# A change to a kernel

A Trainium2 kernel in raw Bass. Each change is traced through the code before it is run; then its result is given, and at the end why.

## The inputs

From the reference program:

~~~python
kernel_name = 'mk_adaln_d1_jaxref_r8_4c51af'
~~~

The reference program's inputs, by name, type and shape:

~~~text
L0_attn_x: float32 [1, 2048, 256]
L0_attn_in_proj_w: float32 [1160, 256]
L0_attn_conv_w: float32 [640, 4]
L0_attn_conv_b: float32 [640]
L0_attn_dt_bias: float32 [8]
L0_attn_A_log: float32 [8]
L0_attn_D: float32 [8]
L0_attn_norm_w: float32 [512]
L0_attn_out_proj_w: float32 [256, 512]
L0_ffn_router_w: float32 [256, 64]
L0_ffn_router_bias: float32 [64]
L0_ffn_wg: float32 [64, 256, 64]
L0_ffn_wu: float32 [64, 256, 64]
L0_ffn_wd: float32 [64, 64, 256]
L0_ffn_swg: float32 [2, 256, 256]
L0_ffn_swu: float32 [2, 256, 256]
L0_ffn_swd: float32 [2, 256, 256]
L0_c: float32 [1, 256]
L0_wmod: float32 [256, 1536]
~~~

## The kernel

This version passes the check below. Parts that the changes do not touch are left out, as marked.

~~~python
from contextlib import ExitStack
import concourse.bass as bass
from concourse import mybir
F32 = mybir.dt.float32
I32 = mybir.dt.int32
U32 = mybir.dt.uint32
ALU = mybir.AluOpType
ACT = mybir.ActivationFunctionType
AX = mybir.AxisListType
P = 128
S = 2048
H = 256
KH = H // P
EI = 512
KE = EI // P
NH, HP, N = 8, 64, 64
# ... lines 17 to 20 left out
G2 = 2
GT = G2 * P
GROUPS = S // GT
TILES = S // P
# ... lines 25 to 36 left out
    def __init__(self, sem, per, ahead=1):
        self.sem, self.per, self.ahead = sem, per, ahead
# ... lines 39 to 45 left out
def build(nc, x, w_in, conv, rows8, norm_w, w_out, w_router, rbias, w_gu, w_d, w_sgu, w_sd, cvec, w_mod, d_cols, out):
    with ExitStack() as ctx:
        def sb(name, shape, dt=F32):
            return ctx.enter_context(nc.sbuf_tensor(name, shape, dt))
        def sem(name):
            return ctx.enter_context(nc.semaphore(name))
        events = []
        def event(name, per, ahead=1):
            events.append(Event(sem(name), per, ahead))
            return events[-1]
        def dma_event(name, dmas=1):
            return Event(sem(name), 16 * dmas, ahead=0)
        expert_in = nc.dram_tensor("expert_in", (NE * REGION, H), F32).ap()
# ... lines 59 to 63 left out
        x_all = sb("x_all", [P, TILES, H])
# ... lines 65 to 72 left out
        run = sb("run", [P, NE])
# ... lines 74 to 116 left out
        r8 = part(2, NH)
# ... lines 118 to 121 left out
        before = part(P)
# ... lines 123 to 127 left out
        c_in = part(KH)
# ... lines 129 to 160 left out
        x1 = part(G2, H)
# ... lines 162 to 165 left out
        h2 = part(G2, H)
        h2T = part(KH, GT)
        h2s = part(G2, H)
# ... lines 169 to 184 left out
        wm = arena[:, mod_at:mod_at + KH * 6 * H].rearrange("p (k n) -> p k n", k=KH)
# ... lines 186 to 199 left out
        xsT = part(KH, QT * P)
        aT = part(QT * P, rows=FF)
        rows_at = top[0]
        xsb = [part(QT, H) for _ in range(2)]
        top[0] = rows_at
        pk_i = part(TILES * TOP, dt=I32)
        st_i = part(TILES * TOP, dt=I32)
        n_i = part(TILES * TOP, dt=I32)
        st_f = part(TILES * TOP)
        n_f = part(TILES * TOP)
        back = part(TILES * TOP)
        inlast = part(TILES * TOP)
        pos2 = part(TILES * TOP, dt=U32)
        top[0] = 0
        third = {"of": gu, "size": NE * KH * P}
        yg = [part(G2 * TOP, H, **third) for _ in range(2)]
# ... lines 216 to 221 stand in the diff
        s_csilu = sem("c_silu_ready")
        s_modp = sem("mod_in_psum")
# ... lines 224 to 230 stand in the diff
        rstd1_ready = event("rstd1_ready", 1)
        z1_ready = event("z1_ready", 2)
        z1T_done = event("z1T_done", 1)
        hT_ready = event("hT_ready", 2)
        convp_done = event("convp_done", 3)
        cin_ready = event("cin_ready", 3)
        dts_ready = event("dts_ready", 1)
        halo_saved = event("halo_saved", 1)
        tap_done = event("tap_done", CJ * (TAPS - 1))
        gatep_done = event("gatep_done", 2)
        xc_ready = event("xc_ready", 3)
        gs_ready = event("gs_ready", 2)
        dtx_ready = event("dtx_ready", 2)
        dte_ready = event("dte_ready", 2)
        dt_ready = event("dt_ready", 2)
        am_ready = event("am_ready", 2)
# ... lines 247 to 254 left out
        xdt_ready = event("xdt_ready", 2)
        xdd_ready = event("xdd_ready", 2)
        tap0_done = event("tap0_done", CJ)
        yd_done = event("yd_done", 2)
        yo_done = event("yo_done", 2)
        sn_done = event("sn_done", 2)
        smul_done = event("state_scaled", 2)
        state_ready = event("state_ready", 2)
        y1_done = event("y1_done", 2)
        y2_done = event("y2_done", 2)
        yf_done = event("yf_done", 2)
        ssq_ready = event("ssq_ready", 2)
        vy_ready = event("vy_ready", 1)
        rstdy_ready = event("rstdy_ready", 1)
        yT_done = event("yT_done", 2)
        yTs_ready = event("yTs_ready", 2)
# ... lines 271 to 276 stand in the diff
        rstd2_ready = event("rstd2_ready", 1)
        h2_step = event("h2_step", 4)
        h2_ready = event("h2_ready", 2)
        h2T_done = event("h2T_done", 1)
        h2T_ready = event("h2T_ready", 1)
        h2T_kept = event("h2T_kept", 1)
        lg_done = event("lg_done", 1)
        lgs_ready = event("lgs_ready", 1)
        lb_ready = event("lb_ready", 1)
        nm_ready = event("nm_ready", 1)
        el_ready = event("el_ready", 2)
        m8_ready = event("m8_ready", 2)
        ix_ready = event("ix_ready", 2)
        ixf_ready = event("ixf_ready", 1)
        oh_ready = event("oh_ready", 1)
        mask_ready = event("mask_ready", 1)
# ... lines 293 to 296 left out
        h2s_ready = event("h2_rows_copied", 1)
        run_ready = event("run_ready", 2)
        scattered = dma_event("scattered", G2 * TOP)
        rows_free = event("scattered_rows_free", 1)
# ... lines 301 to 305 left out
        s_fill = sem("padding_filled")
        s_wd = sem("down_loaded")
        s_wsh = sem("shared_loaded")
        s_zero = sem("zeros_ready")
# ... lines 310 to 336 left out
        def wait(eng, ev, g, k=None):
            count = ev.at(g, k)
            if not isinstance(count, int) or count > 0:
                eng.wait_ge(ev.sem, count)
        def wait_alone(eng, ev, g, k=None):
            eng.wait_ge(ev.sem, ev.at(g, k))
            eng.sem_inc(s_alone, 1)
        def staggered(eng, step):
            def at(i):
                step(*(g if 0 <= g < GROUPS else None for g in (i - 3, i - 2, i - 1, i, i + 1)))
            for i in range(-1, 3):
                at(i)
            with eng.Fori(3, GROUPS - 1) as i:
                step(i - 3, i - 2, i - 1, i, i + 1)
            for i in range(GROUPS - 1, GROUPS + 3):
                at(i)
        def tok(c):
            return slice(c * P, (c + 1) * P)
        @block.sync
# ... lines 356 to 372 stand in the diff
            with sp.Fori(0, GROUPS - 1) as g:
                wait(sp, scattered, g)
                sp.sem_inc(rows_free.sem, 1)
            L = GROUPS - 1
            wait(sp, gatep_done, L)
            wait(sp, halo_saved, L)
            wait(sp, xc_ready, L)
            sp.dma_start(wsh, w_sgu.rearrange("(k p) n -> p k n", p=P)).then_inc(s_wsh, 16)
            sp.dma_start(wsd, w_sd.rearrange("(k p) n -> p k n", p=P)).then_inc(s_wsh, 16)
            wait(sp, cw_steps, L)
            wait(sp, pos_ready, L)
            wait(sp, h2s_ready, L)
            wait(sp, run_ready, L)
            wait(sp, scattered, L)
            sp.dma_start(wd, w_d).then_inc(s_wd, 16)
            sp.wait_ge(s_tab, 1)
            def load(i, p):
                r = i * 2 + p
                rows = [sp.value_load(tab_i[0:1, bass.ds(r * QT + (XT + q), 1)], min_val=0, max_val=NE * REGION - P)
                        for q in range(2)]
                wait(sp, xsp_done, r - 2)
                for q in range(2):
                    sp.dma_start(xsb[p][:, q, :], expert_in[bass.ds(rows[q], P), :]).then_inc(xs_loaded[q][p].sem, 16)
            with sp.Fori(0, ROUNDS // 2) as i:
                for p in range(2):
                    load(i, p)
            with sp.Fori(0, GROUPS) as g:
                wait(sp, fin_ready, g)
                sp.dma_start(out[bass.ds(g * GT, GT), :].rearrange("(c p) d -> p c d", p=P), fin).then_inc(stored.sem, 16)
                wait(sp, stored, g)
                sp.sem_inc(fin_free.sem, 1)
        @block.gpsimd
        def _(pool):
# ... lines 406 to 409 left out
            pool_.memset(run[:], 0.0).then_inc(s_const, 1)
            pool_.memset(neg_half[:], -0.5).then_inc(s_const, 1)
            pool_.iota(iota_e[:], [[1, NE]], base=0, channel_multiplier=0,
                       allow_small_or_imprecise_dtypes=True).then_inc(s_const, 1)
            pool_.iota(iota8, [[0, 8], [1, NE]], base=0, channel_multiplier=0,
                       allow_small_or_imprecise_dtypes=True).then_inc(s_const, 1)
            pool.wait_ge(s_const, 6)
            pool_.affine_select(out=ident[:], in_=ident[:], compare_op=ALU.not_equal, fill=1.0, base=0,
                                pattern=[[-1, P]], channel_multiplier=1).then_inc(s_const, 1)
            pool_.affine_select(out=tri, in_=ones[:], compare_op=ALU.is_ge, fill=0.0, base=0,
                                pattern=[[1, P]], channel_multiplier=-1).then_inc(s_const, 1)
            pool_.affine_select(out=strict, in_=ones[:], compare_op=ALU.is_gt, fill=0.0, base=0,
                                pattern=[[-1, P]], channel_multiplier=1).then_inc(s_const, 1)
            pool_.affine_select(out=before, in_=ones[:], compare_op=ALU.is_gt, fill=0.0, base=0,
                                pattern=[[1, P]], channel_multiplier=-1).then_inc(s_const, 1)
# ... lines 425 to 434 stand in the diff
                pool_.tensor_tensor(rstd1, ve1, neg_half[:], ALU.pow).then_inc(rstd1_ready.sem, 1)
            def mix_inputs(g, c):
                wait(pool, dt_ready, g)
                if c:
                    wait(pool, seg_done, g, c)
                else:
                    wait(pool, seg_done, g - 1)
                pool_.tensor_tensor(am, bc(av[:, c, :], 2, P), bc(strict, 1, NH), ALU.mult).then_inc(am_ready.sem, 1)
            def mix_values(g, c):
                xs = xTs[:, c, :].rearrange("p (h d) -> p h d", d=HP)
                o = xdt[:, c, :].rearrange("p (h d) -> p h d", d=HP)
                wait(pool, xTs_ready, g, c + 1)
                wait(pool, yd_done, g - 1, c + 1)
                pool_.tensor_tensor(o, xs, bc(dt[:, c, :], 2, HP), ALU.mult).then_inc(xdt_ready.sem, 1)
                wait(pool, xdt_ready, g, c + 1)
# ... lines 450 to 454 left out
                wait(pool, y2_done, g, c + 1)
                wait(pool, gs_ready, g, c + 1)
                pool_.tensor_tensor(y[:, c, :], y[:, c, :], gs[:, c, :], ALU.mult).then_inc(yf_done.sem, 1)
            def rsqrt_rms(g):
                wait(pool, vy_ready, g)
                wait(pool, att_done, g - 1)
                pool_.tensor_tensor(rstdy, vy, neg_half[:], ALU.pow).then_inc(rstdy_ready.sem, 1)
            def rsqrt_route(g):
                wait(pool, ve2_ready, g)
                wait(pool, h2_step, g - 1)
                pool_.tensor_tensor(rstd2, ve2, neg_half[:], ALU.pow).then_inc(rstd2_ready.sem, 1)
            def count(g):
                wait(pool, rank_done, g)
                wait(pool, run_ready, g - 1)
                pool_.tensor_tensor(run[:], run[:], mask[:, 0, :], ALU.add).then_inc(run_ready.sem, 1)
                wait(pool, run_ready, g, 1)
                pool_.tensor_tensor(run[:], run[:], mask[:, 1, :], ALU.add).then_inc(run_ready.sem, 1)
            def scatter(g):
                wait_alone(pool, pos_ready, g)
                wait_alone(pool, h2s_ready, g)
                for c in range(G2):
                    for k in range(TOP):
                        j = c * TOP + k
                        pool_.indirect_dma_start(expert_in, bass.IndirectOffsetOnAxis(ap=pos[:, j:j + 1], axis=0),
                                                 h2s[:, c, :], None).then_inc(scattered.sem, 16)
            def step(s, q, r, g, f):
                if g is not None:
                    mix_inputs(g, 0)
                    mix_inputs(g, 1)
                if s is not None:
                    count(s)
                if f is not None:
                    rsqrt_front(f)
                if r is not None:
                    rsqrt_rms(r)
                if g is not None:
                    mix_values(g, 0)
# ... lines 492 to 497 stand in the diff
                    rsqrt_route(r)
                if g is not None:
                    gate(g, 1)
            staggered(pool, step)
            pool.wait_ge(s_tab, 1)
            wait(pool, scattered, GROUPS - 1)
            def load(i, p):
                r = i * 2 + p
                rows = [pool.value_load(tab_i[0:1, bass.ds(r * QT + (XT + q), 1)], min_val=0, max_val=NE * REGION - P)
                        for q in (2, 3)]
                wait_alone(pool, xsp_done, r - 2)
                for q in (2, 3):
                    pool.dma_start(xsb[p][:, q, :], expert_in[bass.ds(rows[q - 2], P), :]).then_inc(xs_loaded[q][p].sem, 16)
            with pool.Fori(0, ROUNDS // 2) as i:
                for p in range(2):
                    load(i, p)
            pool.wait_ge(s_sel, 11)
            for p in range(2):
                wait(pool, ys_stored[p], ROUNDS // 2 - 1)
            for g in range(GROUPS):
                for c in range(G2):
                    for k in range(TOP):
                        j = c * TOP + k
                        at = (g * G2 + c) * TOP + k
                        if g >= 2:
                            wait(pool, comb_ready, g - 2, j + 1)
                        pool_.indirect_dma_start(yg[g % 2][:, j, :], None, expert_out[:, :],
                                                 bass.IndirectOffsetOnAxis(ap=pos2[:, at:at + 1], axis=0))\
                             .then_inc(gathered[j][g % 2].sem, 16)
        @block.scalar
# ... lines 528 to 537 stand in the diff
                for k in range(KH):
                    sc.activation(hT[:, k, :], B6[:, k * GT:(k + 1) * GT], ACT.Identity, bias=col1[:, k:k + 1],
                                  scale=col1[:, KH + k:KH + k + 1]).then_inc(hT_ready.sem, 1)
            def taps0(f, js):
                for j in js:
                    wait(a, cin_ready, f, j // 2 + 1)
                    wait(a, xc_ready, f - 1)
                    sc.activation(acc[:, j, :], cin[:, j, 0:GT], ACT.Identity, bias=cvw[:, j, TAPS:TAPS + 1],
                                  scale=cvw[:, j, 0:1]).then_inc(tap0_done.sem, 1)
            def front_conv_in(f):
                wait(a, halo_saved, f - 1)
                for n, b in enumerate((B7, B6)):
                    wait(a, convp_done, f, n + 1)
                    sc.activation(cin[:, 2 * n:2 * n + 2, TAPS - 1:], b[:, :].rearrange("p (j t) -> p j t", j=2),
                                  ACT.Copy).then_inc(cin_ready.sem, 1)
                    taps0(f, (2 * n, 2 * n + 1))
                wait(a, convp_done, f, 3)
                wait(a, dtx_ready, f - 1)
                sc.activation(cin[:, 4, TAPS - 1:], B7[:, 0:GT], ACT.Copy).then_inc(cin_ready.sem, 1)
                sc.activation(dts, B7[:, GT:GT + G2 * NH].rearrange("p (c h) -> p c h", c=G2), ACT.Copy)\
                  .then_inc(dts_ready.sem, 1)
                taps0(f, (4,))
            def front_silu(f):
# ... lines 561 to 564 left out
                sc.activation(xc, acc[:, 0:KE, :], ACT.Silu).then_inc(xc_ready.sem, 1)
                sc.activation(BT, acc[0:N, KE, :], ACT.Silu).then_inc(xc_ready.sem, 1)
                sc.activation(CT, acc[N:P, KE, :], ACT.Silu).then_inc(xc_ready.sem, 1)
                for c, b in enumerate((B6, B7)):
                    wait(a, gatep_done, f, c + 1)
                    wait(a, yf_done, f - 1, c + 1)
                    sc.activation(gs[:, c, :], b[:, :], ACT.Silu).then_inc(gs_ready.sem, 1)
            def front_exp(f):
                wait(a, dtx_ready, f)
                sc.activation(lnp, nab, ACT.Exp).then_inc(dte_ready.sem, 1)
            def front_ln(f):
                wait(a, dte_ready, f, 1)
                sc.activation(lnp, lnp, ACT.Ln, bias=1.0).then_inc(dte_ready.sem, 1)
            def mix_small(g, c):
# ... lines 579 to 582 left out
                sc.activation(ed[:, c, :], B2[:, 0:3 * NH], ACT.Exp).then_inc(gb_ready.sem, 1)
                wait(a, gm_ready, g - 1, c + 1)
                wait(a, sn_done, g - 1, c + 1)
                sc.activation(gb[:, c, :], B2[:, P:2 * P + N], ACT.Copy).then_inc(gb_ready.sem, 1)
            def mix_xT(g, c):
                wait(a, xT_done, g, c + 1)
                wait(a, xdt_ready, g - 1, c + 1)
                sc.activation(xTs[:, c, :], B3[:, :], ACT.Copy).then_inc(xTs_ready.sem, 1)
            def mix_E(g, c):
                wait(a, seg_done, g, c + 1)
                wait(a, yd_done, g - 1, c + 1)
                sc.activation(E[c], wide[:, :].rearrange("p (h l) -> p h l", l=P), ACT.Exp).then_inc(E_ready.sem, 1)
            def mix_square(g, c):
                wait(a, yf_done, g, c + 1)
                wait(a, vy_ready, g - 1)
                if c:
                    wait(a, ssq_ready, g, c)
                else:
                    wait(a, ssq_ready, g - 1)
                sc.activation(junk, y[:, c, :], ACT.Square, accum_out=ssq[:, c:c + 1]).then_inc(ssq_ready.sem, 1)
            def mix_yT(g, c):
                wait(a, yT_done, g, c + 1)
                wait(a, op_done, g - 1, c + 1)
                sc.activation(yT[:, c, :], B3[:, :], ACT.Copy).then_inc(yTs_ready.sem, 1)
            def route_h2T(g):
                wait(a, lg_done, g - 1)
                wait(a, h2T_kept, g - 1)
                wait(a, h2T_done, g)
                sc.activation(h2T, B3[:, :].rearrange("p (k t) -> p k t", k=KH), ACT.Copy).then_inc(h2T_ready.sem, 1)
# ... lines 612 to 617 stand in the diff
                for c in range(G2):
                    sc.activation(el[:, c, :], lgs[:, c, :], ACT.Exp, bias=nm[:, c:c + 1]).then_inc(el_ready.sem, 1)
            def step(s, q, r, g, f):
                if g is not None:
                    mix_small(g, 0)
                    mix_xT(g, 0)
                    mix_E(g, 0)
                if r is not None:
                    mix_yT(r, 0)
                if g is not None:
                    mix_small(g, 1)
                if q is not None:
                    route_h2T(q)
                if g is not None:
                    mix_xT(g, 1)
                    mix_E(g, 1)
                if f is not None:
                    front_hT(f)
                if r is not None:
                    mix_yT(r, 1)
# ... lines 638 to 645 stand in the diff
                if f is not None:
                    front_ln(f)
                    front_silu(f)
                if g is not None:
                    mix_square(g, 1)
            staggered(a, step)
            def shared(g):
                for j in range(KS):
                    wait(a, shp_done, g, j + 1)
                    wait(a, hid_ready, g - 1, j + 1)
                    sc.activation(shg[:, j, :], up_bank[j][:, 0:GT], ACT.Silu).then_inc(shg_ready.sem, 1)
            wait(a, halo_saved, GROUPS - 1)
            wait(a, gatep_done, GROUPS - 1)
            for g in range(EARLY):
                shared(g)
            wait(a, scattered, GROUPS - 1)
            def x_copy(r):
                wait(a, xsp_done, r)
                wait(a, gup_done, r - 1)
                sc.activation(xsT[:, 0, :], wide[:, 0:QT * P], ACT.Copy).then_inc(xsT_ready.sem, 1)
            def store(i, p):
                r = i * 2 + p
                wait(a, ys_ready, r)
                a.dma_start(expert_out[bass.ds(r * (QT * P), QT * P), :].rearrange("(q p) d -> p q d", p=P), ysb[p])\
                 .then_inc(ys_stored[p].sem, 16)
            def round_(i, p, more=True):
# ... lines 672 to 674 left out
                sc.activation(sg, B2[:, :].rearrange("p (q f) -> p q f", q=QT)[:, :, 0:FF], ACT.Silu).then_inc(sg_ready.sem, 1)
                if more:
                    x_copy(r + 1)
            def rows_out(i, p):
# ... lines 679 to 681 left out
                sc.activation(ysb[p][:, 0:2, :], B4[:, :].rearrange("p (q d) -> p q d", q=2), ACT.Copy).then_inc(ys_ready.sem, 1)
# ... lines 683 to 699 left out
            with a.Fori(EARLY, GROUPS) as g:
                shared(g)
        @block.tensor
        def _(pe):
# ... lines 704 to 706 left out
            for n in range(2 * KH):
                for k in range(KH):
                    mm = te.matmul(B2[:, n:n + 1], wm[:, k, n * P:(n + 1) * P], c_silu[:, k:k + 1],
                                   start=(k == 0), stop=(k == KH - 1))
            mm.then_inc(s_modp, 4)
            for n, b in ((2, B4), (3, B5), (4, B6), (5, B7)):
                for k in range(KH):
                    mm = te.matmul(b[:, 0:H], c_silu[:, k:k + 1].broadcast_to([P, P]), wm[:, k, n * H:(n + 1) * H],
# ... lines 715 to 740 left out
            def front_gate(f, c):
                wait(pe, cin_ready, f, 2 + c)
                if c:
                    wait(pe, dts_ready, f)
                for k in range(KH):
                    mm = te.matmul((B6, B7)[c][:, :], hT[:, k, tok(c)], wi[:, k, 0:EI], start=(k == 0), stop=(k == KH - 1))
                mm.then_inc(gatep_done.sem, 1)
# ... lines 748 to 758 left out
            def mix_xT(g, c, r=None, q=None):
                if not c:
                    wait(pe, state_ready, g - 1)
                elif q is not None:
                    wait(pe, h2T_ready, q)
                elif r is not None:
# ... lines 765 to 779 left out
            def mix_y(g, c, r=None, q=None):
                wait(pe, M_ready, g, c + 1)
                wait(pe, xdt_ready, g, c + 1)
                if c:
                    wait(pe, y2_done, g, c)
                    wait(pe, y1_done, g, c)
                else:
                    wait(pe, att_done, g - 1)
                for j in range(KE):
                    te.matmul(B4[:, j * P:(j + 1) * P], xc[:, j, tok(c)], diag_d[:, j, :], start=(j == 0), stop=False)
                for h in range(NH):
                    mm = te.matmul(B4[:, h * HP:(h + 1) * HP], E[c][:, h, :], xdt[:, c, h * HP:(h + 1) * HP],
                                   start=False, stop=(h == NH - 1))
                mm.then_inc(yd_done.sem, 1)
                if c:
                    wait(pe, state_ready, g, c)
                else:
                    wait(pe, state_ready, g - 1)
                    if q is not None:
                        wait(pe, lgs_ready, q)
                te.matmul(B5[:, :], CT[:, tok(c)], state, start=True, stop=True).then_inc(yo_done.sem, 1)
                wait(pe, xdd_ready, g, c + 1)
                if not c and r is not None:
                    wait(pe, yTs_ready, r)
                elif not c:
                    wait(pe, xTs_ready, g)
                te.matmul(B3[0:N, :], gb[:, c, P:P + N], xdd[:, c, :], start=True, stop=True).then_inc(sn_done.sem, 1)
            def mix_yT(r, c, g, q):
                wait(pe, yf_done, r, c + 1)
                if g is not None:
                    wait(pe, xTs_ready, g, c + 1)
                elif c:
                    wait(pe, h2T_ready, q)
                else:
                    wait(pe, state_ready, r)
                for j in range(KE):
                    mm = te.transpose(B3[:, j * P:(j + 1) * P], y[:, c, j * P:(j + 1) * P], ident[:])
                mm.then_inc(yT_done.sem, 1)
# ... lines 818 to 826 left out
            def route_turn(q, r):
                wait(pe, h2_ready, q)
                if r is not None:
                    wait(pe, yTs_ready, r, 1)
                for k in range(KH):
                    for c in range(G2):
                        mm = te.transpose(B3[:, k * GT + c * P:k * GT + (c + 1) * P], h2[:, c, k * P:(k + 1) * P], ident[:])
                mm.then_inc(h2T_done.sem, 1)
            def route_logits(q):
                wait(pe, h2T_ready, q)
                wait(pe, ohr_ready, q - 1)
                if isinstance(q, int):
                    wait(pe, y1_done, min(q + 1, GROUPS - 1))
# ... lines 840 to 856 left out
            def step(s, q, r, g, f):
                if g is not None:
                    mix_small(g, 0)
                    mix_xT(g, 0)
                    mix_seg(g, 0)
                if r is not None:
                    mix_yT(r, 0, g, q)
                if g is not None:
                    mix_small(g, 1)
                if q is not None:
                    route_turn(q, r)
                if r is not None:
                    mix_out(r, 0)
                if g is not None:
                    mix_xT(g, 1, r, q)
# ... lines 872 to 881 stand in the diff
                if f is not None:
                    front_conv(f)
                if g is not None:
# ... lines 885 to 894 stand in the diff
                    wait(pe, hid_ready, g - 1, j + 1)
                    for u in range(2):
                        for k in range(KH):
                            mm = te.matmul(up_bank[j][:, u * GT:(u + 1) * GT], wsh[:, k, u * SH + j * P:u * SH + (j + 1) * P],
                                           h2T_all[:, k, bass.ds(g * GT, GT)], start=(k == 0), stop=(k == KH - 1))
                    mm.then_inc(shp_done.sem, 1)
                wait(pe, hid_ready, g)
                for c in range(G2):
                    wait(pe, shx_ready, g - 1, c + 1)
                    for j in range(KS):
                        mm = te.matmul(wide[:, c * 512:c * 512 + H], hid[:, j, tok(c)], wsd[:, j, :],
                                       start=(j == 0), stop=(j == KS - 1))
                    mm.then_inc(shd_done.sem, 1)
            wait(pe, run_ready, GROUPS - 1)
            wait(pe, ohr_ready, GROUPS - 1)
            te.matmul(B5[:, 0:NE], ones[:], run[:], start=True, stop=True).then_inc(s_count, 1)
            wait(pe, h2T_kept, GROUPS - 1)
# ... lines 912 to 927 left out
            def expert_of(r):
                return [pe.value_load(tab_i[0:1, bass.ds(r * QT + q, 1)], min_val=0, max_val=(NE - 1) * H) for q in range(QT)]
            def up(r, offs):
                wait(pe, xsT_ready, r)
                wait(pe, act_ready, r - 1)
                for q in range(QT):
                    for k in range(KH):
                        mm = te.matmul(B2[:, q * P:(q + 1) * P], xsT[:, k, q * P:(q + 1) * P],
                                       gu[:, bass.ds(offs[q] + k * P, P)], start=(k == 0), stop=(k == KH - 1))
                mm.then_inc(gup_done.sem, 1)
            def down(r, offs):
                wait(pe, aT_ready, r)
                wait(pe, ys_ready, r - 1)
                for q in range(QT):
                    mm = te.matmul((B4, B5)[q // 2][:, (q % 2) * H:(q % 2 + 1) * H], aT[:, q * P:(q + 1) * P],
                                   wd[0:FF, bass.ds(offs[q], H)], start=True, stop=True)
# ... lines 944 to 984 left out
            with pe.Fori(EARLY, GROUPS) as g:
                shared(g)
        @block.vector
        def _(dve):
# ... lines 989 to 992 left out
            dve.wait_ge(s_csilu, 2)
            ve.tensor_scalar(neg_a, neg_a, -1.0, None, ALU.mult).then_inc(s_mod, 1)
            dve.wait_ge(s_modp, 8)
            ve.tensor_copy(col1[:, 0:KH], B2[:, 0:KH]).then_inc(s_mod, 1)
            ve.tensor_scalar(col1[:, KH:2 * KH], B2[:, KH:2 * KH], 1.0, None, ALU.add).then_inc(s_mod, 1)
            ve.tensor_copy(sb_row, B5[:, 0:H]).then_inc(s_mod, 1)
            ve.tensor_scalar(cb_row, B6[:, 0:H], 1.0, None, ALU.add).then_inc(s_mod, 1)
            for n, (b, row, tmp) in enumerate(((B4, ga_row, z1[:, 0, :]), (B7, gb_row[:], z1[:, 1, :]))):
                v = 2 + 4 * n
                ve.tensor_copy(tmp, b[:, 0:H]).then_inc(s_vec, 1)
                dve.wait_ge(s_vec, v + 1)
                ve.scalar_tensor_tensor(out=row, in0=tmp, scalar=-1.0, in1=tmp, op0=ALU.mult, op1=ALU.max).then_inc(s_vec, 1)
                dve.wait_ge(s_vec, v + 2)
                ve.tensor_scalar(row, row, 0.25, None, ALU.max).then_inc(s_vec, 1)
                ve.tensor_scalar(tmp, tmp, 0.0, 2.0, ALU.is_ge, ALU.mult).then_inc(s_vec, 1)
# ... lines 1008 to 1014 stand in the diff
            for j in range(KE):
                ve.tensor_scalar(diag_d[:, j, :], ident[:], dcol[:, j:j + 1], None, ALU.mult).then_inc(s_mod, 1)
# ... lines 1017 to 1022 stand in the diff
                    wait_alone(dve, stats1, f, c + 1)
                    ve.bn_aggr(mv1[:, c, :], st6[:, c, :]).then_inc(mv1_ready.sem, 1)
                wait(dve, mv1_ready, f)
                wait(dve, rstd1_ready, f - 1)
                ve.tensor_scalar(ve1, mv1[:, :, 1], LN_EPS, None, ALU.add).then_inc(ve1_ready.sem, 1)
            def front_z(f):
                wait(dve, rstd1_ready, f)
                wait(dve, z1T_done, f - 1)
                for c in range(G2):
                    ve.tensor_scalar(z1[:, c, :], x_all[:, f * G2 + c, :], mv1[:, c, 0:1], rstd1[:, c:c + 1],
                                     ALU.subtract, ALU.mult).then_inc(z1_ready.sem, 1)
            def front_conv(f, js):
                for k in range(1, TAPS):
                    for n, j in enumerate(js):
                        if k == 1:
# ... lines 1038 to 1046 left out
            def front_dtx(f):
                wait(dve, dts_ready, f)
                wait(dve, dt_ready, f - 1)
                ve.tensor_tensor(dtx, dts, bc(r8[:, 0, :], 1, G2), ALU.add).then_inc(dtx_ready.sem, 1)
# ... lines 1051 to 1068 left out
            def mix_y(g, c):
                heads = lambda ap: ap.rearrange("p (h d) -> p h d", d=HP)
                wait(dve, yo_done, g, c + 1)
                wait(dve, yT_done, g - 1, c + 1)
                wait(dve, ssq_ready, g - 1, c + 1)
                ve.tensor_tensor(heads(y[:, c, :]), heads(B5[:, :]), bc(ed[:, c, 0:NH], 2, HP), ALU.mult)\
                  .then_inc(y1_done.sem, 1)
                ve.tensor_tensor(heads(state), heads(state), bc(ed[0:N, c, 2 * NH:], 2, HP), ALU.mult)\
                  .then_inc(smul_done.sem, 1)
                wait(dve, y1_done, g, c + 1)
                ve.tensor_tensor(y[:, c, :], y[:, c, :], B4[:, :], ALU.add).then_inc(y2_done.sem, 1)
                wait(dve, smul_done, g, c + 1)
                wait(dve, sn_done, g, c + 1)
                ve.tensor_tensor(state, state, B3[0:N, :], ALU.add).then_inc(state_ready.sem, 1)
            def mix_rms(g):
                wait(dve, ssq_ready, g)
                wait(dve, rstdy_ready, g - 1)
                ve.tensor_scalar(vy, ssq, 1.0 / EI, RMS_EPS, ALU.mult, ALU.add).then_inc(vy_ready.sem, 1)
            def mix_residual(g, c):
# ... lines 1088 to 1093 stand in the diff
                ve.tensor_tensor(x1[:, c, :], x1[:, c, :], x_all[:, g * G2 + c, :], ALU.add).then_inc(x1_ready.sem, 1)
            def route_stats(g):
# ... lines 1096 to 1102 stand in the diff
                wait(dve, mv2_ready, g)
                wait(dve, rstd2_ready, g - 1)
                ve.tensor_scalar(ve2, mv2[:, :, 1], LN_EPS, None, ALU.add).then_inc(ve2_ready.sem, 1)
            def route_norm(g):
                wait(dve, rstd2_ready, g)
                wait(dve, h2T_done, g - 1)
                wait(dve, h2s_ready, g - 1)
                for c in range(G2):
                    ve.tensor_scalar(h2[:, c, :], x1[:, c, :], mv2[:, c, 0:1], rstd2[:, c:c + 1],
                                     ALU.subtract, ALU.mult).then_inc(h2_step.sem, 1)
                for c in range(G2):
                    wait(dve, h2_step, g, c + 1)
                    ve.tensor_tensor(h2[:, c, :], h2[:, c, :], cb_row, ALU.mult).then_inc(h2_step.sem, 1)
                for c in range(G2):
                    wait(dve, h2_step, g, c + 3)
                    ve.tensor_tensor(h2[:, c, :], h2[:, c, :], sb_row, ALU.add).then_inc(h2_ready.sem, 1)
            def route(g):
# ... lines 1120 to 1136 left out
                ve.tensor_copy(idx_all[:, bass.ds(g * (G2 * TOP), G2 * TOP)], ixf)
# ... lines 1138 to 1140 left out
            def weigh(g):
# ... lines 1142 to 1147 left out
                wait(dve, cw_steps, g, 2)
                ve.tensor_reduce(csum, four(cw), AX.X, ALU.add).then_inc(cw_steps.sem, 1)
                wait(dve, cw_steps, g, 3)
                ve.reciprocal(rcs, csum).then_inc(cw_steps.sem, 1)
                wait(dve, cw_steps, g, 4)
                ve.tensor_tensor(four(cw_all[:, bass.ds(g * (G2 * TOP), G2 * TOP)]), four(cw), bc(rcs, 2, TOP), ALU.mult)\
                  .then_inc(cw_steps.sem, 1)
            def send(q):
                o4 = lambda ap: ap.rearrange("p (c k) e -> p c k e", c=G2)
                wait(dve, rank_done, q)
                ve.tensor_tensor(o4(ohr), o4(oh), bc(B5[:, 0:G2 * NE].rearrange("p (c e) -> p c e", c=G2), 2, TOP), ALU.mult)\
                  .then_inc(ohr_ready.sem, 1)
                wait(dve, ohr_ready, q)
                ve.tensor_reduce(rank, ohr, AX.X, ALU.add).then_inc(rank_ready.sem, 1)
                wait(dve, rank_ready, q)
                wait(dve, rows_free, q - 1)
# ... lines 1164 to 1171 stand in the diff
                if r is not None:
                    mix_rms(r)
                if q is not None:
                    route_norm(q)
                if g is not None:
                    mix_M(g, 0)
                if r is not None:
                    mix_residual(r, 0)
                if f is not None:
                    front_z(f)
                if g is not None:
                    mix_M(g, 1)
                if r is not None:
                    mix_residual(r, 1)
                if q is not None:
# ... lines 1187 to 1196 stand in the diff
                    front_dtx(f)
                    front_conv(f, (4,))
                    front_halo(f)
                if g is not None:
                    mix_y(g, 1)
                if f is not None:
                    front_dt(f)
                if q is not None:
                    send(q)
            staggered(dve, step)
            dve.wait_ge(s_count, 1)
            plan = [0]
            def planned(ins):
                plan[0] += 1
                ins.then_inc(s_plan, 1)
                dve.wait_ge(s_plan, plan[0])
# ... lines 1213 to 1233 left out
            ve.tensor_scalar(tab[:, 1:2], tab[:, 10:11], tab[:, 3:4], None, ALU.mult).then_inc(s_cols, 1)
            def shared_hidden(g):
                for j in range(KS):
                    wait(dve, shg_ready, g, j + 1)
                    wait(dve, shd_done, g - 1)
                    ve.tensor_tensor(hid[:, j, :], shg[:, j, :], up_bank[j][:, GT:], ALU.mult).then_inc(hid_ready.sem, 1)
            def shared_sum(g):
                for c in range(G2):
                    wait(dve, shd_done, g, c + 1)
                    wait(dve, base_ready, g - 1)
                    ve.tensor_tensor(sh_x[:, c, :], wide[:, c * 512:c * 512 + H], gb_row[:], ALU.mult)\
                      .then_inc(shx_ready.sem, 1)
                for c in range(G2):
                    wait(dve, shx_ready, g, c + 1)
                    ve.tensor_tensor(x_all[:, g * G2 + c, :], sh_x[:, c, :], x_all[:, g * G2 + c, :], ALU.add)\
                      .then_inc(base_ready.sem, 1)
# ... lines 1250 to 1255 stand in the diff
            for g in range(1, EARLY):
                shared_hidden(g)
                shared_sum(g)
            wait(dve, scattered, GROUPS - 1)
            def x_copy(r):
                wait(dve, xsp_done, r)
                wait(dve, gup_done, r - 1)
                ve.tensor_copy(xsT[:, 1, :], wide[:, QT * P:]).then_inc(xsT_ready.sem, 1)
            def choose(r, p):
                wait(dve, sel_steps, r - 1)
                ve.tensor_tensor(selw[0], bc(iota_e[:], 1, 2), bc(idx_all[:, bass.ds(r * 2, 2)], 2, NE), ALU.is_equal)\
                  .then_inc(sel_steps.sem, 1)
            def chosen(r, k):
                wait(dve, sel_steps, r, k)
                if k == 1:
                    ve.tensor_tensor(selw[1], selw[0], bc(pack[:], 1, 2), ALU.mult).then_inc(sel_steps.sem, 1)
                else:
                    ve.tensor_reduce(pk_all[:, bass.ds(r * 2, 2)], selw[1], AX.X, ALU.add).then_inc(sel_steps.sem, 1)
# ... lines 1274 to 1330 left out
            def gather(i, p):
                g = i * 2 + p
                for c in range(G2):
                    for k in range(TOP):
                        j = c * TOP + k
                        wait(dve, gathered[j][p], i)
                        if k:
                            wait(dve, comb_ready, g, j)
                            ve.scalar_tensor_tensor(out=comb[:, c, :], in0=yg[p][:, j, :],
                                                    scalar=cw_all[:, bass.ds(g * (G2 * TOP) + j, 1)],
                                                    in1=comb[:, c, :], op0=ALU.mult, op1=ALU.add).then_inc(comb_ready.sem, 1)
                        else:
                            wait(dve, fin_steps, g - 1)
                            ve.tensor_scalar(comb[:, c, :], yg[p][:, j, :], cw_all[:, bass.ds(g * (G2 * TOP) + j, 1)], None,
# ... lines 1345 to 1349 left out
                for c in range(G2):
                    wait(dve, fin_steps, g, c + 1)
                    ve.tensor_tensor(fin[:, c, :], fin[:, c, :], x_all[:, g * G2 + c, :], ALU.add).then_inc(fin_ready.sem, 1)
            with dve.Fori(EARLY // 2, GROUPS // 2) as i:
# ... lines 1354 to 1357 left out
            for i in range((GROUPS - EARLY) // 2, GROUPS // 2):
                for p in range(2):
                    gather(i, p)
def kernel(L0_attn_x, L0_attn_in_proj_w, L0_attn_conv_w, L0_attn_conv_b, L0_attn_dt_bias, L0_attn_A_log, L0_attn_D,
# ... lines 1362 to 1374 left out
    data = {
# ... lines 1376 to 1378 left out
        "rows8": np.stack([rows(v) for v in (L0_attn_dt_bias, L0_attn_A_log)], axis=1),
# ... lines 1380 to 1387 left out
        "cvec": columns(arr(L0_c)[0]),
        "w_mod": arr(L0_wmod),
# ... lines 1390 to 1397 left out
~~~

## The check

Each version is built for the chip and then run in the instruction-level simulator with its race detector on. The run must end, and the outputs must be finite and agree with the reference within bounds. A version can fail by a data race, a semaphore race, a deadlock, NaN or inf, wrong values, a read of memory that it has not written, or a refusal by the build. The simulator fills memory that was never written with NaN and refuses most reads of bytes that still belong to an earlier tile. The race detector takes semaphore waits and drains, with what follows from them, as order. Queue order serves between TensorE's matmuls and transposes, except in the row-tile case below; on another engine it does not order a compute instruction's write after an earlier compute instruction's read, whatever the distance. It also counts as data races, when nothing orders them, two engines on one PSUM bank and 32-partition quadrant, reads included; two matmuls from different row tiles of one tiling mode into one bank and quadrant; and two Pool instructions in which different Q7 cores both read or both write the same 16 partitions, the cores being counted from each operand's start partition. A wait on an engine's compute instruction covers its earlier compute instructions. Most reads of SBUF or PSUM bytes last written under another tensor's name are refused, padding included.

## Change 1, to the kernel above

~~~diff
--- before.py
+++ after.py
@@ -216,6 +216,7 @@
         comb = part(G2, H, **third)
         fin = part(G2, H, **third)
         s_x = sem("x_loaded")
+        s_c = sem("condition_loaded")
         s_w = sem("weights_loaded")
         s_const = sem("constants_made")
         s_vec = sem("vector_setup")
@@ -224,7 +225,7 @@
         s_mod = sem("mod_ready")
         s_gu = sem("gate_up_loaded")
         s_alone = sem("wait_alone")
-        NW = 12
+        NW = 7
         stats1 = event("stats1", 2)
         mv1_ready = event("mv1_ready", 2)
         ve1_ready = event("ve1_ready", 1)
@@ -271,6 +272,7 @@
         op_done = event("op_done", 2)
         att_done = event("att_done", 2)
         x1_ready = event("x1_ready", 2)
+        x1_kept = event("x1_kept", 1)
         stats2 = event("stats2", 2)
         mv2_ready = event("mv2_ready", 2)
         ve2_ready = event("ve2_ready", 1)
@@ -356,17 +358,19 @@
         def _(sp):
             for ev in events:
                 sp.sem_inc(ev.sem, ev.per * ev.ahead)
-            sp.dma_start(x_all[:], x.rearrange("(t p) d -> p t d", p=P)).then_inc(s_x, 16)
-            sp.dma_start(c_in, cvec).then_inc(s_w, 16)
-            sp.dma_start(wm, w_mod.rearrange("(k p) n -> p k n", p=P)).then_inc(s_w, 16)
+            x_tiles = x.rearrange("(t p) d -> p t d", p=P)
+            sp.dma_start(c_in, cvec).then_inc(s_c, 16)
+            sp.dma_start(r8, rows8).then_inc(s_c, 16)
+            sp.dma_start(wm, w_mod.rearrange("(k p) n -> p k n", p=P)).then_inc(s_c, 16)
+            sp.dma_start(x_all[:, 0:G2, :], x_tiles[:, 0:G2, :]).then_inc(s_x, 16)
             sp.dma_start(wi, w_in.rearrange("(k p) n -> p k n", p=P)).then_inc(s_w, 16)
             sp.dma_start(cvw, conv).then_inc(s_w, 16)
-            sp.dma_start(r8, rows8).then_inc(s_w, 16)
             sp.dma_start(nw, norm_w).then_inc(s_w, 16)
             sp.dma_start(wo, w_out.rearrange("(k p) n -> p k n", p=P)).then_inc(s_w, 16)
             sp.dma_start(wr, w_router.rearrange("(k p) n -> p k n", p=P)).then_inc(s_w, 16)
             sp.dma_start(rb, rbias).then_inc(s_w, 16)
             sp.dma_start(dcol, d_cols).then_inc(s_w, 16)
+            sp.dma_start(x_all[:, G2:, :], x_tiles[:, G2:, :]).then_inc(s_x, 16)
             sp.wait_ge(s_zero, 1)
             sp.dma_start(expert_in.rearrange("(e r) d -> r e d", e=NE)[0:P, :, :], bc(zeros[:], 1, NE)).then_inc(s_fill, 16)
             sp.dma_start(gu[:], w_gu).then_inc(s_gu, 16)
@@ -425,10 +429,8 @@
             pool_.iota(pidx[:], [[0, 1]], base=0, channel_multiplier=1,
                        allow_small_or_imprecise_dtypes=True).then_inc(s_const, 1)
             pool.wait_ge(s_const, 11)
-            pool.wait_ge(s_w, 16 * (NW - 2))
             pool.wait_ge(s_modp, 8)
             pool.wait_ge(s_mod, 3)
-            pool.wait_ge(s_fill, 16)
             def rsqrt_front(f):
                 wait(pool, ve1_ready, f)
                 wait(pool, z1_ready, f - 1)
@@ -492,6 +494,8 @@
                     mix_values(g, 1)
                 if s is not None:
                     scatter(s)
+                elif q is not None:
+                    pool.wait_ge(s_fill, 16)
                 if g is not None:
                     gate(g, 0)
                 if r is not None:
@@ -528,10 +532,11 @@
         def _(act_e):
             a = act_e
             sc = nc.scalar
-            a.wait_ge(s_w, 16 * (NW - 2))
+            a.wait_ge(s_c, 48)
             sc.activation(c_silu, c_in, ACT.Silu).then_inc(s_csilu, 1)
             sc.activation(neg_a, r8[:, 1, :], ACT.Exp).then_inc(s_csilu, 1)
             a.wait_ge(s_vec, 2)
+            a.wait_ge(s_w, 16 * NW)
             def front_hT(f):
                 wait(a, z1T_done, f)
                 wait(a, gatep_done, f - 1)
@@ -612,6 +617,13 @@
             def keep_h2T(g):
                 wait(a, h2T_ready, g)
                 sc.activation(h2T_all[:, :, bass.ds(g * GT, GT)], h2T, ACT.Copy).then_inc(h2T_kept.sem, 1)
+            def keep_x1(g):
+                wait(a, x1_ready, g)
+                sc.activation(x_all[:, bass.ds(g * G2, G2), :], x1, ACT.Copy).then_inc(x1_kept.sem, 1)
+            def copy_rows(q):
+                wait(a, h2_ready, q)
+                wait(a, rows_free, q - 1)
+                sc.activation(h2s, h2, ACT.Copy).then_inc(h2s_ready.sem, 1)
             def route_exp(g):
                 wait(a, nm_ready, g)
                 wait(a, cw_steps, g - 1)
@@ -638,8 +650,13 @@
                 if q is not None:
                     route_exp(q)
                     keep_h2T(q)
+                if r is not None:
+                    keep_x1(r)
                 if f is not None:
                     front_conv_in(f)
+                if q is not None:
+                    copy_rows(q)
+                if f is not None:
                     front_exp(f)
                 if g is not None:
                     mix_square(g, 0)
@@ -872,10 +889,11 @@
                     mix_seg(g, 1)
                 if f is not None:
                     front_zT(f)
+                if r is not None:
+                    mix_yT(r, 1, g, q)
                 if q is not None:
                     route_logits(q)
                 if r is not None:
-                    mix_yT(r, 1, g, q)
                     mix_out(r, 1)
                 if g is not None:
                     mix_y(g, 0, r, q)
@@ -885,10 +903,9 @@
                     mix_y(g, 1)
                 if f is not None:
                     front_gate(f, 0)
+                    front_gate(f, 1)
                 if q is not None:
                     send(q, g)
-                if f is not None:
-                    front_gate(f, 1)
             staggered(pe, step)
             def shared(g):
                 for j in range(KS):
@@ -1008,7 +1025,7 @@
                 dve.wait_ge(s_vec, v + 4)
                 ins = ve.scalar_tensor_tensor(out=row, in0=tmp, scalar=-1.0, in1=row, op0=ALU.add, op1=ALU.mult)
                 ins.then_inc(s_mod, 1)
-            dve.wait_ge(s_w, 16 * (NW - 2))
+            dve.wait_ge(s_w, 16 * NW)
             for j in range(KE):
                 ve.tensor_scalar(wo[:, j, :], wo[:, j, :], nw[:, j:j + 1], None, ALU.mult).then_inc(s_mod, 1)
             dve.wait_ge(s_const, 11)
@@ -1017,6 +1034,8 @@
             dve.wait_ge(s_mod, 15)
             dve.wait_ge(s_x, 16)
             def front_stats(f):
+                if isinstance(f, int) and f == 1:
+                    dve.wait_ge(s_x, 32)
                 for c in range(G2):
                     ve.bn_stats(st6[:, c, :], x_all[:, f * G2 + c, :]).then_inc(stats1.sem, 1)
                 for c in range(G2):
@@ -1088,6 +1107,7 @@
                 wait(dve, op_done, g, c + 1)
                 wait(dve, rstdy_ready, g)
                 wait(dve, h2_step, g - 1)
+                wait(dve, x1_kept, g - 1)
                 ve.scalar_tensor_tensor(out=x1[:, c, :], in0=B4[:, 0:H], scalar=rstdy[:, c:c + 1], in1=ga_row,
                                         op0=ALU.mult, op1=ALU.mult).then_inc(att_done.sem, 1)
                 wait(dve, att_done, g, c + 1)
@@ -1096,7 +1116,6 @@
                 for c in range(G2):
                     wait(dve, x1_ready, g, c + 1)
                     ve.bn_stats(st6b[:, c, :], x1[:, c, :]).then_inc(stats2.sem, 1)
-                    ve.tensor_copy(x_all[:, g * G2 + c, :], x1[:, c, :])
                 for c in range(G2):
                     wait_alone(dve, stats2, g, c + 1)
                     ve.bn_aggr(mv2[:, c, :], st6b[:, c, :]).then_inc(mv2_ready.sem, 1)
@@ -1164,8 +1183,6 @@
                 ve.scalar_tensor_tensor(out=pos, in0=ixf, scalar=float(REGION), in1=rank, op0=ALU.mult, op1=ALU.add)\
                   .then_inc(pos_ready.sem, 1)
                 ve.tensor_copy(rank_all[:, bass.ds(q * (G2 * TOP), G2 * TOP)], rank)
-                wait(dve, h2_ready, q)
-                ve.tensor_copy(h2s, h2).then_inc(h2s_ready.sem, 1)
             def step(s, q, r, g, f):
                 if f is not None:
                     front_stats(f)
@@ -1187,10 +1204,10 @@
                     route(q)
                 if r is not None:
                     route_stats(r)
+                if g is not None:
+                    mix_y(g, 0)
                 if q is not None:
                     weigh(q)
-                if g is not None:
-                    mix_y(g, 0)
                 if f is not None:
                     front_conv(f, (0, 1))
                     front_conv(f, (2, 3))
@@ -1250,6 +1267,7 @@
             wait(dve, xc_ready, GROUPS - 1)
             wait(dve, gatep_done, GROUPS - 1)
             shared_hidden(0)
+            wait(dve, x1_kept, GROUPS - 1)
             shared_sum(0)
             dve.wait_ge(s_tabp, 1)
             ve.tensor_copy(tab_i[0:1, :], B5[0:1, 0:2 * XT]).then_inc(s_tab, 1)
~~~

### Trace

1. Hunks, in diff order.
 - New semaphore `s_c`; `NW` goes 12 to 7.
 - New event `x1_kept`, per 1.
 - SP loads: `c_in`, `r8`, `wm` now count on `s_c`. `x_all` is split into `[:, 0:G2, :]` and `[:, G2:, :]`, both counting on `s_x`. The other seven loads stay on `s_w`.
 - Pool prologue loses its `s_w` and `s_fill` waits; `s_fill` is awaited in `step` when `s` is None and `q` is set.
 - ACT prologue waits `s_c` 48, later `s_w` 112. ACT gains `keep_x1` (x1 to x_all) and `copy_rows` (h2 to h2s).
 - PE: `mix_yT(r, 1)` moves ahead of `route_logits`; `front_gate(f, 1)` moves ahead of `send`.
 - DVE: `s_w` wait is 112; `front_stats` waits `s_x` 32 at f = 1; `mix_residual` waits `x1_kept`; the two copies go; `mix_y(g, 0)` moves ahead of `weigh`; `shared_sum(0)` is preceded by an `x1_kept` wait.

2. Do the weight counts fit? Before, `s_w` had c_in, wm, wi, cvw, r8, nw, wo, wr, rb, dcol: ten, equal to NW - 2. After: wi, cvw, nw, wo, wr, rb, dcol: seven, 7 * 16 = 112 = 16 * NW. `s_c` has three, 48. Both waits ask for the full total, so no subset of DMAs can meet them. Closed.

3. Do PE and Pool still see loaded data? PE reads `wm` with `c_silu`; ACT writes `c_silu` after `s_c` 48, which includes `wm`. The PE prologue's own waits are left out. Front work on PE needs z1, which DVE makes after `s_w` 112, so `wi` follows by order. `r8` in `front_dtx` is reached after `dve.wait_ge(s_csilu, 2)`, behind `s_c` 48. Pool's printed work uses `neg_half`, `ve1`, `dt` and such, all made behind those waits.

4. Is `expert_in` padded before the first scatter? Trips run i = -1 to 10 with GROUPS = 8. At i = 2, s is None and q = 0, so Pool waits `s_fill` 16; at i = 3, s = 0 and scatter(0) follows on the same queue. Closed by `elif q is not None: pool.wait_ge(s_fill, 16)`.

5. The split of x, in numbers. SP issues `x_all[:, 0:G2, :]` with `s_x` += 16, then the seven weight loads, then `x_all[:, G2:, :]` with `s_x` += 16. Between the two there is no `sp.wait_ge`; the first one printed after them is `sp.wait_ge(s_zero, 1)`. So both DMAs can be in flight together.
 DVE reaches `dve.wait_ge(s_x, 16)`, and `front_stats(0)` then reads `x_all[:, 0]` and `[:, 1]`. Can 16 be reached without the first DMA being whole? Each has 128 partitions outermost, hence 16 engines, each adding 1 when its own share lands. The Trainium skill's DMA page says the engines finish independently, completion is not FIFO per issuing engine, and two DMAs in flight sharing a semaphore can satisfy a threshold with the later one's early increments; it asks for one semaphore per in-flight transfer. Example: 15 engines finish both transfers while one is still on the first, giving 30, past 16, with that engine's partitions unwritten.

6. Could something else force the first part home before the second is issued? `s_w` and `s_c` are awaited by ACT and DVE, not by SP. The DVE waits before it, `s_w` 112 and `s_mod` 15, do not hold SP back. The loads between share the queue, but queue position is no completion order across the 16 engines. Does `s_w` 112 cover the first x DMA through strongly ordered increments? Each semaphore write lands after earlier writes of its own SDMA engine; but that would need every one of the sixteen engines to carry the waited loads last, and the checker's order is stated as waits and drains. Even if the bytes had landed, the wait on 16 could still be met by increments of either DMA. The suspicion stands: a wait that different increments can meet.

7. Is the second wait sound? `front_stats(1)` occurs at i = 0, f = 1, an int, and waits 32, the full total. Later groups follow on DVE. Only the wait on 16 is open.

8. ACT's `keep_x1(r)`: writes x_all group r after both `x1_ready` counts. DVE's last earlier reads of that group are the residual adds that signal `x1_ready`, and the stats reads precede them. The next write of x1 waits `x1_kept, g - 1`. The reader in `shared_sum(0)` is behind `wait(dve, x1_kept, GROUPS - 1)`. Closed.

9. `copy_rows(q)`: h2 read after `h2_ready`, h2s overwritten after `rows_free, q - 1`, set by SP after all four scatters of q - 1. h2 is rewritten only after `h2s_ready, g - 1`. Can it deadlock? At trip i ACT waits for scatter(s = q - 1) of the same trip. Pool reaches it after `mix_values(g, 1)`, which needs xTs copies that ACT issued earlier in the trip, and after `rsqrt_rms(r)`, which needs vy, made early on DVE. `pos_ready` of s came from DVE's previous trip. No cycle in the printed lines.

10. PE and DVE order. `mix_yT(r, 1)` before `route_logits(q)` needs `yf_done` of r and `xTs_ready` of g, neither depending on this trip's logits. DVE waits `op_done` in `mix_residual(r, 1)` before `route(q)`; PE's logits precede `mix_out(r, 1)` and wait on earlier-trip `ohr_ready` and `y1_done`, so there is no cycle. DVE's `mix_y(g, 0)` needs `yo_done`, behind `lgs_ready, q`; the lines setting it are left out, inside or beside `route`, which still comes first. `front_gate(f, 1)` before `send` needs `dts_ready` from ACT; ACT reaches that without this trip's `rank_done`.

11. Operands: ACT Copies SBUF to SBUF in fp32 are legal, and no tile is added.

12. Weighing: the only unclosed place is `dve.wait_ge(s_x, 16)` with two unordered 16-step DMAs on `s_x`. It is met at the setup end, on the first group, and does not depend on data. It also leaves x_all's read unordered with its load, but the semaphore itself is the ambiguous object, so a semaphore race is forecast. Some doubt remains over how the detector treats DMAs of one queue.

Verdict before the run: it fails with a semaphore race (chance of passing: 22 in 100).

### Result

The version passed the check.

## Why change 1 passed

A near version failed with a data race:

~~~text
RaceCondition: Single-core race (core 0)
WRITE(expert_in) without proper synchronization with prior op WRITE(expert_in) that updates padding_filled to 16, but this WRITE only waited on padding_filled >= 0. Both are SDMA packets (numbered per (queue, engine) ring, over the whole run, in the order their producers registered them): prior is packets on HWDGE queue of SP (qSPDynamicHW) engines 0,1,2,3,4,5,6,7,8,9,10,11,12,13,14,15 (#12 on engine 0); current is packet #0 on SWDGE queue 0 (qPoolDynamic) engine 0: different DMA queues, and nothing but a waited semaphore orders packets across queues. Remedy: wait the earlier DMA's semaphore b [cut]
[cut]
~~~

From that version to this one:

~~~diff
--- before.py
+++ after.py
@@ -473,6 +473,4 @@
                 pool_.tensor_tensor(run[:], run[:], mask[:, 1, :], ALU.add).then_inc(run_ready.sem, 1)
             def scatter(g):
-                if isinstance(g, int) and g == 0:
-                    pool.wait_ge(s_fill, 16)
                 wait_alone(pool, pos_ready, g)
                 wait_alone(pool, h2s_ready, g)
@@ -497,4 +495,6 @@
                 if s is not None:
                     scatter(s)
+                elif q is not None:
+                    pool.wait_ge(s_fill, 16)
                 if g is not None:
                     gate(g, 0)
~~~

The easiest break is the padding order. SP fills `expert_in` with `.then_inc(s_fill, 16)`, and Pool later scatters into the same DRAM. The change removes the prologue's `pool.wait_ge(s_fill, 16)`, so a new wait must precede the first scatter.

In `staggered`, trips -1 to 2 run with Python integers. Trip 3, the first with a scatter, lies in `with eng.Fori(3, GROUPS - 1) as i:`, where `s` is `i - 3`, a loop value. The near version's `if isinstance(g, int) and g == 0:` is therefore never true, and no wait is emitted. Its message agrees: the WRITE "only waited on padding_filled >= 0".

Here `elif q is not None:` holds at trip 2, where `s` is None and `q` is 0, so one wait for the full 16 stands on Pool's queue before the loop. The message gives the rule: only a waited semaphore orders packets across queues.

The shared `s_x` also holds, likely as follows. `dve.wait_ge(s_w, 16 * NW)` precedes `dve.wait_ge(s_x, 16)`. The `wi` load follows the first x load on SP's queue, its source, and so the destination of the same shape, has 128 partitions outermost, and by the Trainium skill's DMA page it then uses 16 engines. Each engine's strongly ordered increment lands after its earlier writes.

On a chip. No chip run of this version is shown, and a pass in the simulator leaves that open.

The trace in hindsight. Step 6 went wrong. Step 5's example of 30 leaves out the earlier wait on `s_w`, and steps 7 and 12 rest on step 6. It named the deciding condition, "that would need every one of the sixteen engines to carry the waited loads last", and did not test it. The loads need not be last. One full-width load after the first x transfer is enough: `w_in.rearrange("(k p) n -> p k n", p=P)`. Once `s_w` is 112, each engine has posted that load's increment, so the first x data and its 16 increments on `s_x` are in. Early increments of the second x load can no longer stand in for missing ones. Step 6's "Even if the bytes had landed" fails for the same reason, and its account of the checker's order drops the words "with what follows from them".

Step 4 reached the right line but did not separate the integer trips from the `Fori` trips, which is the point the near version missed. Step 9's "all four scatters" uses a value of `TOP` that is not printed; the code gives `G2 * TOP`. Step 3's "all made behind those waits" does not fit `neg_half`, which Pool fills in its own setup and which `pool.wait_ge(s_const, 11)` covers; the step's conclusion is not affected.

To carry over. When a one-time wait moves into a staggered loop, check that its guard really holds in some trip, at or before the first access it must order; a test for a Python integer does not hold for the loop value of `Fori(3, GROUPS - 1)` here. When two DMAs share a semaphore, check whether an earlier wait on a later full-width load of the same HWDGE queue already covers the first one on every engine.
